# A change to a kernel

A Trainium2 kernel in raw Bass. Each change is traced through the code before it is run; then its result is given, and at the end why.

## The inputs

From the reference program:

~~~python
kernel_name = 'mk_early_fusion_embed_d1_tok_img768_r4_56ce98'
~~~

The reference program's inputs, by name, type and shape:

~~~text
x: float32 [8, 3, 96, 96]
x_txt: int32 [8, 128]
mask_BS_i1_0: int32 [8, 128]
L0_tok_conv_w: float32 [192, 3, 16, 16]
L0_tok_conv_b: float32 [192]
L0_tok_pos_table: float32 [1024, 192]
L0_txt_emb_word: float32 [8000, 192]
L0_txt_emb_pos: float32 [1024, 192]
L0_txt_emb_ln_s: float32 [192]
L0_txt_emb_ln_b: float32 [192]
L0_txt_Wq: float32 [4, 192, 192]
L0_txt_bq: float32 [4, 192]
L0_txt_Wk: float32 [4, 192, 192]
L0_txt_bk: float32 [4, 192]
L0_txt_Wv: float32 [4, 192, 192]
L0_txt_bv: float32 [4, 192]
L0_txt_Wo: float32 [4, 192, 192]
L0_txt_bo: float32 [4, 192]
L0_txt_ln1_s: float32 [4, 192]
L0_txt_ln1_b: float32 [4, 192]
L0_txt_W1: float32 [4, 192, 768]
L0_txt_b1: float32 [4, 768]
L0_txt_W2: float32 [4, 768, 192]
L0_txt_b2: float32 [4, 192]
L0_txt_ln2_s: float32 [4, 192]
L0_txt_ln2_b: float32 [4, 192]
L0_attn_w_q: float32 [192, 192]
L0_attn_w_k: float32 [192, 192]
L0_attn_w_v: float32 [192, 192]
L0_attn_w_o: float32 [192, 192]
L0_attn_b_o: float32 [192]
L0_ffn_in_weight: float32 [768, 192]
L0_ffn_in_bias: float32 [768]
L0_ffn_out_weight: float32 [768, 192]
~~~

## The kernel

This version passes the check below. Parts that the changes do not touch are left out, as marked.

~~~python
from contextlib import ExitStack
import numpy as np
import concourse.bass as bass
from concourse import mybir
F32 = mybir.dt.float32
F32R = mybir.dt.float32r
I32 = mybir.dt.int32
U32 = mybir.dt.uint32
ALU = mybir.AluOpType
ACT = mybir.ActivationFunctionType
AX_X = mybir.AxisListType.X
B, T, D, H, HD, L, FF = 8, 128, 192, 12, 16, 4, 768
IMG_SIDE, PATCH, CH = 96, 16, 3
NI = (IMG_SIDE // PATCH) ** 2
N = NI + T
NH = N // 2
KT, KD = 2, 96
HG, R, PADH = 3, 4, 32
QKP = HG * R * PADH
FC = FF // 128
PW = CH * PATCH * PATCH
PC = PW // 128
IT, IP = 4, 2 * NI
PAIRS = B // 2
STEPS = L * PAIRS
W = 64
VA = HD + 1
SCALE = 0.25
MASKED = -1e30
PADKEYS = W
EPS_TXT, EPS_JOINT = 1e-12, 1e-5
VOCAB = 8000
TS = 6
JG, JR = 4, 3
JS = 2 * JG
def program(nc, a_, out):
    ctx = ExitStack()
    with ctx:
        def sb(name, shape, dt=F32):
            return ctx.enter_context(nc.sbuf_tensor(name, shape, dt))
        def sem(name):
            return ctx.enter_context(nc.semaphore(name))
        def sems(name, n):
            return [sem(f"{name}{i}") for i in range(n)]
        joined = nc.dram_tensor("joined", (B, N, D), F32, kind="Internal").ap()
        qkv_dram = [nc.dram_tensor(f"{n}_dram", (B, N * D), F32, kind="Internal").ap() for n in "qkv"]
# ... lines 47 to 52 left out
        wo = sb("wo", [KD + 1, KT, D])
        w1 = sb("w1", [KD + 1, KT, FF])
        w2 = sb("w2", [128, FC, D])
# ... lines 56 to 77 left out
        hid = sb("hid", [128, STEPS + PAIRS, 2, D])
        free = hid[:].rearrange("p s u d -> p (s u d)")
        def borrowed(slot, n):
            return free[:, slot * 2 * D:slot * 2 * D + n]
# ... lines 82 to 86 left out
        hT = sb("hT", [KD + 1, KT, 2 * T])
# ... lines 88 to 92 left out
        va = sb("va", [128, 2, H, VA])
# ... lines 94 to 100 left out
        aT = sb("aT", [KD + 1, KT, 2 * T])
# ... lines 102 to 106 left out
        h1b = sb("h1b", [128, 2, D])
# ... lines 108 to 136 left out
        jn1 = sb("jn1", [NH, 2, D])
        jx1T = h1T[:, :, 0:2 * NH]
        jf = f[:, :, 0:2 * NH]
        jout = sb("jout", [NH, 2, D])
        bank = [ctx.enter_context(nc.psum_tensor(f"bank{i}", [128, 512], F32)) for i in range(8)]
        S_BANK, T_BANK, O_BANK, M_BANK = bank[0:2], bank[2:4], bank[4], bank[5:8]
        UP_AT, QK_AT = (0, 1, 2), (0, 1, 2)
        JUP_AT, JQ_AT, JK_AT = (1, 0), (2, 1), (0, 2)
        s_ids, s_embtab, s_mask, s_patches, s_conv, s_const = (sem(f"s_{n}_loaded") for n in (
            "ids", "embtab", "mask", "patches", "conv", "const"))
        s_jw = sem("s_joint_weights_loaded")
        s_words = sems("s_words_loaded", PAIRS)
        dma_w = {n: sem(f"s_dma_{n}") for n in ("wqkv", "wo", "ln1", "w1", "w2", "ln2")}
# ... lines 150 to 159 left out
        s_pair_in, s_hT_ps, s_hT = sem("s_pair_in"), sem("s_hT_psum"), sem("s_hT")
        s_qk_ps, s_kh, s_qk = sem("s_qk_psum"), sem("s_qk_high"), sem("s_qk_split")
        def qk(s, hg):
            return HG * s + hg + 1
        s_v_ps, s_va = sem("s_v_psum"), sem("s_va")
        s_score, s_masked, s_max, s_centred, s_prob, s_pT_ps, s_pT, s_pv = (sem(f"s_{n}") for n in (
            "score", "masked", "max", "centred", "prob", "pT_psum", "pT", "pv"))
        def group(s, i):
            return TS * s + i + 1
        s_norm = sems("s_norm", 3)
        s_att, s_aT_ps, s_aT, s_wo_ps = sem("s_att"), sem("s_aT_psum"), sem("s_aT"), sem("s_wo_psum")
        s_z = sems("s_z", 2)
        s_st, s_mv, s_ve, s_rs = sems("s_stats", 2), sems("s_mean_var", 2), sems("s_var_eps", 2), sems("s_rstd", 2)
        s_scl = sems("s_scaled", 2)
        s_h1, s_h1b, s_h1T_ps, s_h1T = sem("s_h1"), sem("s_h1_with_bias"), sem("s_h1T_psum"), sem("s_h1T")
        s_up, s_gelu, s_down = sems("s_up_psum", 3), sems("s_gelu", 3), sem("s_down_psum")
# ... lines 176 to 179 left out
        def sixth(n, i):
            return 6 * n + i + 1
# ... lines 182 to 189 left out
        def half_of(b, c):
            return 2 * b + c + 1
        def nth(b, i):
            return JS * b + i + 1
# ... lines 194 to 213 left out
            def load(name, l):
                if name == "w2":
                    sp.dma_start(w2[:], a_["w2"][bass.ds(l, 1)].rearrange("o (c p) d -> p (o c) d", p=128)).then_inc(dma_w[name], 16)
                    sp.dma_start(b2[:], a_["b2"][bass.ds(l, 1), :].partition_broadcast(128).rearrange("p o d -> p (o d)")).then_inc(dma_w[name], 16)
                elif name in ("ln1", "ln2"):
                    src = a_[name][bass.ds(l, 1)].rearrange("o a d -> (o a) d").partition_broadcast(128)
                    sp.dma_start({"ln1": ln1, "ln2": ln2}[name][:], src).then_inc(dma_w[name], 16)
                else:
                    dst = {"wqkv": wqkv, "wo": wo, "w1": w1}[name]
                    sp.dma_start(dst[:], a_[name][bass.ds(l, 1)].rearrange("o p k d -> (o p) k d")).then_inc(dma_w[name], 16)
# ... lines 224 to 243 left out
            def to_joined(p):
                sp.wait_ge(s_hid, STEPS + p + 1)
                for b in (2 * p, 2 * p + 1):
                    sp.dma_start(joined[b, NI:N], hid[:, STEPS + p, b % 2, :]).then_inc(s_img_stored, 16)
                sp.wait_ge(s_img_stored, 16 * (2 + 2 * p + 2))
                for b in (2 * p, 2 * p + 1):
                    sp.dma_start(x[:, b], joined[b].rearrange("(p u) d -> p u d", u=2)).then_inc(s_x, 16)
                sp.wait_ge(s_x, 32 * p + 32)
            def store_qkv(p):
                for u in range(2):
                    for j in range(3):
                        sp.wait_ge(s_qkv_sb, sixth(p, 3 * u + j))
                        sp.dma_start(qkv_dram[j][2 * p + u].rearrange("(p c) -> p c", c=2 * D),
                                     qkv[3 * u + j][:].rearrange("p u d -> p (u d)")).then_inc(s_qkv_stored[3 * u + j], 16)
            def load_heads(b):
                for j in range(3):
                    src = qkv_dram[j][bass.ds(b, 1), :].rearrange("o (h p c) -> p (o h) c", h=H, c=2 * HD)
                    sp.dma_start(raw[j].rearrange("p h u d -> p h (u d)"), src).then_inc(s_heads[j], 16)
# ... lines 262 to 275 left out
            def next_heads(b):
                sp.wait_ge(j_qdup, b + 1)
                sp.wait_ge(j_kdup, b + 1)
                sp.wait_ge(j_va, b + 1)
                load_heads(b + 1)
# ... lines 281 to 290 left out
        def _(pool):
# ... lines 292 to 309 left out
            for p in range(PAIRS):
                pool.wait_ge(s_e[2], p + 1)
                g.tensor_scalar(e_var[:, 2 * p:2 * p + 2], e_mv[:, 2 * p:2 * p + 2, 1], EPS_TXT, None, ALU.add).then_inc(s_evar, 1)
                pool.wait_ge(s_evar, p + 1)
                g.tensor_tensor(e_rstd[:, 2 * p:2 * p + 2], e_var[:, 2 * p:2 * p + 2], neg_half[:, 0:2], ALU.pow).then_inc(s_erstd, 1)
            g.memset(zeros[:], 0.0)
            g.memset(jva[:], 1.0).then_inc(s_pset, 1)
            def stage(s):
                pool.wait_ge(s_hid, s + 1)
                if not isinstance(s, int) or s > 0:
                    pool.wait_ge(s_hT_ps, s)
                g.tensor_copy(pair_in[:], hid[:, bass.ds(s, 1), :, :].rearrange("p o u d -> p (o u) d")).then_inc(s_pair_in, 1)
            def rstd(which, done):
                pool.wait_ge(s_mv[which], done)
                g.tensor_tensor(ve[which][:], mv[which][:, :, 1], eps[:, 0, :], ALU.add).then_inc(s_ve[which], 1)
                pool.wait_ge(s_ve[which], done)
                g.tensor_tensor(rs[which][:], ve[which][:], neg_half[:, 0:2], ALU.pow).then_inc(s_rs[which], 1)
            def centre_steps(s, lo, hi):
                for i in range(lo, hi):
                    u, hg = i // HG, i % HG
                    pool.wait_ge(s_max, group(s, i))
                    m = mx[:, u, R * hg:R * hg + R].unsqueeze(2).to_broadcast([128, R, T])
                    g.tensor_tensor(ps[i][:], ps[i][:], m, ALU.subtract).then_inc(s_centred, 1)
            def with_bias(y):
                pool.wait_ge(s_h1, y + 1)
                pool.wait_ge(ok_w["w2"], y + 1)
                pool.wait_ge(s_z[1], y + 1)
                g.tensor_tensor(h1b[:], h1[:], b2[:].unsqueeze(1).to_broadcast([128, 2, D]), ALU.add).then_inc(s_h1b, 1)
            def step(s, first=False, second=False, last=False):
                centre_steps(s, 2, 4)
                if not first:
                    rstd(0, s)
                centre_steps(s, 4, 5)
                if not first and not second:
                    rstd(1, s - 1)
                if not first:
                    with_bias(s - 1)
                centre_steps(s, 5, TS)
                if not last:
                    centre_steps(s + 1, 0, 2)
                if not last and (not isinstance(s, int) or s + 2 < STEPS):
                    stage(s + 2)
            stage(0)
            stage(1)
# ... lines 354 to 359 left out
            def x_rstd(p):
                for u in range(2):
                    pool.wait_ge(s_xmv[u], p + 1)
                    g.tensor_tensor(xve[u][:], xmv[u][:, :, 1], eps[0:NH, 1, :], ALU.add).then_inc(s_xve[u], 1)
                    pool.wait_ge(s_xve[u], p + 1)
                    g.tensor_tensor(xrs[u][:], xve[u][:], neg_half[0:NH, 0:2], ALU.pow).then_inc(s_xrs[u], 1)
# ... lines 366 to 376 left out
            def doubled(b, first):
                for j, (pad, done, used) in enumerate(((qpad, j_qdup, j_qT_ps), (kpad, j_kdup, j_kT_ps))):
                    pool.wait_ge(s_heads[j], 16 * b + 16)
                    if not first:
                        pool.wait_ge(used, 2 * b)
                    for u in range(2):
                        twice = raw[j][:, :, u, :].unsqueeze(2).to_broadcast([NH, H, 2, HD])
                        i = g.tensor_tensor(pad[:, u], twice, zeros[:].unsqueeze(1).unsqueeze(1).to_broadcast([NH, H, 2, HD]), ALU.add)
                    i.then_inc(done, 1)
            def values(b, first):
                pool.wait_ge(s_heads[2], 16 * b + 16)
                if not first:
                    pool.wait_ge(j_pv, JS * b)
                g.tensor_tensor(jva[:, :, :, 0:HD].rearrange("p u h d -> p h u d"), raw[2],
                                zeros[:].unsqueeze(1).unsqueeze(1).to_broadcast([NH, H, 2, HD]), ALU.add).then_inc(j_va, 1)
            def j_rstd(y):
                pool.wait_ge(j_mv, y + 1)
                g.tensor_tensor(xve[0][:], xmv[0][:, :, 1], eps[0:NH, 1, :], ALU.add).then_inc(j_ve, 1)
                pool.wait_ge(j_ve, y + 1)
                g.tensor_tensor(xrs[0][:], xve[0][:], neg_half[0:NH, 0:2], ALU.pow).then_inc(j_rs, 1)
# ... lines 397 to 406 left out
        @block.scalar
        def _(act):
            a = nc.scalar
            def qk_high(s, hg, first):
                act.wait_ge(s_qk_ps, qk(s, hg))
                if not first:
                    act.wait_ge(s_score, group(s - 1, HG + hg))
                ps_ = M_BANK[QK_AT[hg]]
                a.activation(q_hi[:, hg, :], ps_[:, 0:2 * T], ACT.Copy)
                for r in range(R):
                    rows_ = slice(PADH * r, PADH * r + PADH)
                    i = a.activation(k_hi[rows_, hg, :, r, :], ps_[rows_, 2 * T:4 * T].rearrange("p (u t) -> p u t", u=2), ACT.Copy)
                i.then_inc(s_kh, 1)
            def values(s, first):
                act.wait_ge(s_v_ps, s + 1)
                if not first:
                    act.wait_ge(s_pv, group(s - 1, TS - 1))
                a.activation(va[:, :, :, 0:HD], M_BANK[0][:, 0:2 * D].rearrange("p (u h d) -> p u h d", u=2, h=H), ACT.Copy).then_inc(s_va, 1)
            def transposed_attention(y, first):
                act.wait_ge(s_aT_ps, y + 1)
                if not first:
                    act.wait_ge(s_wo_ps, y)
                a.activation(aT[0:KD, :, :], M_BANK[1][0:KD, :].rearrange("p (k t) -> p k t", k=KT), ACT.Copy).then_inc(s_aT, 1)
            def gelu(y, c, first=False):
                act.wait_ge(s_up[c], y + 1)
                if c == 0 and not first:
                    act.wait_ge(s_down, y)
                a.activation(f[:, 2 * c:2 * c + 2, :], M_BANK[UP_AT[c]][:, :].rearrange("p (c t) -> p c t", c=2), ACT.Gelu).then_inc(s_gelu[c], 1)
            def prob(s, i):
                act.wait_ge(s_centred, group(s, i))
                a.activation(ps[i][:], ps[i][:], ACT.Exp, scale=SCALE).then_inc(s_prob, 1)
            def prob_T(s, i, first):
                act.wait_ge(s_pT_ps, group(s, i))
                if i >= 2:
                    act.wait_ge(s_pv, group(s, i - 2))
                elif not first:
                    act.wait_ge(s_pv, group(s - 1, i + TS - 2))
                a.activation(pT[i % 2][:], T_BANK[i % 2][:, :].rearrange("p (r t) -> p r t", r=R), ACT.Copy).then_inc(s_pT, 1)
            def step(s, first, second=False, last=False):
                if not first:
                    transposed_attention(s - 1, second)
                prob(s, 1)
                prob_T(s, 0, first)
                prob(s, 2)
                prob_T(s, 1, first)
                prob(s, 3)
                prob_T(s, 2, first)
                prob(s, 4)
                prob_T(s, 3, first)
                prob(s, 5)
                if not first:
                    gelu(s - 1, 0, second)
                prob_T(s, 4, first)
                if not first:
                    gelu(s - 1, 1)
                if not last:
                    qk_high(s + 1, 0, False)
                prob_T(s, 5, first)
                if not first:
                    gelu(s - 1, 2)
                if not last:
                    qk_high(s + 1, 1, False)
                    prob(s + 1, 0)
                    qk_high(s + 1, 2, False)
                    values(s + 1, False)
            act.wait_ge(s_vset, 1)
            act.wait_ge(s_pset, 1)
            for hg in range(HG):
# ... lines 475 to 483 left out
            def qkv_out(p, lo, hi, first=False):
                for i in range(lo, hi):
                    act.wait_ge(s_qkv_ps, sixth(p, i))
                    if not first:
                        act.wait_ge(s_qkv_stored[i], 16 * p)
                    a.activation(qkv[i][:], bank[2 + i % 3][0:NH, 0:2 * D].rearrange("p (h d) -> p h d", h=2), ACT.Copy).then_inc(s_qkv_sb, 1)
            qkv_out(0, 0, 6, True)
            qkv_out(1, 0, 3)
# ... lines 492 to 496 left out
            def j_transposed_attention(y, first):
                act.wait_ge(j_aT_ps, y + 1)
                if not first:
                    act.wait_ge(j_wo_ps, y)
                a.activation(jaT[0:KD, :, :], M_BANK[2][0:KD, 0:4 * NH].rearrange("p (k t) -> p k t", k=KT), ACT.Copy).then_inc(j_aT, 1)
            def j_q_high(b, first):
                for c in range(2):
                    act.wait_ge(j_qT_ps, half_of(b, c))
                    if c == 0 and not first:
                        act.wait_ge(j_score, nth(b - 1, JS - 1))
                    a.activation(jq_hi[:, 2 * c:2 * c + 2, :], M_BANK[JQ_AT[c]][0:JR * PADH, 0:4 * NH].rearrange("p (g t) -> p g t", g=2),
                                 ACT.Copy).then_inc(j_qh, 1)
            def j_k_high(b, c):
                act.wait_ge(j_kT_ps, half_of(b, c))
                for r in range(JR):
                    rows_ = slice(PADH * r, PADH * r + PADH)
                    i = a.activation(jk_hi[rows_, 2 * c:2 * c + 2, r, :], M_BANK[JK_AT[c]][rows_, 0:4 * NH].rearrange("p (g t) -> p g t", g=2), ACT.Copy)
                i.then_inc(j_kh, 1)
            def j_prob(b, i):
                act.wait_ge(j_centred, nth(b, i))
                a.activation(jps[i % 4], jps[i % 4], ACT.Exp, scale=SCALE).then_inc(j_prob_s, 1)
            def j_prob_T(b, i, first):
                act.wait_ge(j_pT_ps, nth(b, i))
                if i >= 2 or not first:
                    act.wait_ge(j_pv, JS * b + i - 1)
                a.activation(jpT[i % 2], T_BANK[i % 2][0:NH, 0:JR * 2 * NH].rearrange("p (r k t) -> p r k t", r=JR, k=2), ACT.Copy).then_inc(j_pT, 1)
            def j_gelu_of(y, c, first=False):
                act.wait_ge(j_up[c], y + 1)
                if c == 0 and not first:
                    act.wait_ge(j_down, y)
                a.activation(jf[:, 3 * c:3 * c + 3, :], M_BANK[JUP_AT[c]][:, 0:6 * NH].rearrange("p (c t) -> p c t", c=3), ACT.Gelu).then_inc(j_gelu[c], 1)
# ... lines 528 to 570 left out
        def _(dve):
# ... lines 572 to 612 left out
            for c in range(2):
                dve.wait_ge(s_img_ps[c], 1)
                v.tensor_tensor(img[:, 2 * c:2 * c + 2, :], bank[c][0:IP, 0:2 * D].rearrange("p (c d) -> p c d", c=2),
                                img_pos[:].unsqueeze(1).to_broadcast([IP, 2, D]), ALU.add).then_inc(s_img[c], 1)
            def hT_copy(s, first):
                dve.wait_ge(s_hT_ps, s + 1)
                if not first:
                    dve.wait_ge(s_v_ps, s)
                v.tensor_copy(hT[0:KD, :, :], M_BANK[2][0:KD, :].rearrange("p (k t) -> p k t", k=KT)).then_inc(s_hT, 1)
            def qk_split(s, hg):
                ps_ = M_BANK[QK_AT[hg]]
                dve.wait_ge(s_kh, qk(s, hg))
                v.scalar_tensor_tensor(qT[:, hg, :], q_hi[:, hg, :].bitcast(F32), low_rows[:, 0:1], ps_[:, 0:2 * T], ALU.mult, ALU.add)
                for r in range(R):
                    rows_ = slice(PADH * r, PADH * r + PADH)
                    i = v.tensor_tensor(k_lo[rows_, hg, :, r, :], ps_[rows_, 2 * T:4 * T].rearrange("p (u t) -> p u t", u=2),
                                        k_hi[rows_, hg, :, r, :].bitcast(F32), ALU.subtract)
                i.then_inc(s_qk, 1)
            def mask_and_max(s, i, first):
                u, hg = i // HG, i % HG
                dve.wait_ge(s_score, group(s, i))
                if not first:
                    dve.wait_ge(s_pT_ps, group(s - 1, i))
                m = mask[:, bass.ds(s, 1), u, :].to_broadcast([128, R, T])
                v.tensor_tensor(ps[i][:], S_BANK[i % 2][:, :].rearrange("p (r t) -> p r t", r=R), m, ALU.add).then_inc(s_masked, 1)
                dve.wait_ge(s_masked, group(s, i))
                v.tensor_reduce(mx[:, u, R * hg:R * hg + R], ps[i][:], AX_X, ALU.max).then_inc(s_max, 1)
            def padded_keys(s):
                dve.wait_ge(s_max, group(s, TS - 1))
                v.tensor_scalar(pad_sum[:], mx[:], 0.5 * MASKED, float(PADKEYS), ALU.is_lt, ALU.mult).then_inc(s_norm[0], 1)
            def normalise(s, first):
                dve.wait_ge(s_norm[0], s + 1)
                dve.wait_ge(s_pv, group(s, TS - 1))
                o = O_BANK[:, 0:2 * H * VA].rearrange("p (u h d) -> p u h d", u=2, h=H)
                v.tensor_tensor(den[:], o[:, :, :, HD], pad_sum[:], ALU.add).then_inc(s_norm[1], 1)
                dve.wait_ge(s_norm[1], s + 1)
                v.reciprocal(rden[:], den[:]).then_inc(s_norm[2], 1)
# ... lines 650 to 652 left out
                v.tensor_tensor(att[:].rearrange("p u (h d) -> p (u h) d", h=H),
                                O_BANK[:, 0:2 * H * VA].rearrange("p (u h d) -> p (u h) d", u=2, h=H)[:, :, 0:HD],
                                rden[:].rearrange("p u h -> p (u h)").unsqueeze(2).to_broadcast([128, 2 * H, HD]), ALU.mult).then_inc(s_att, 1)
            def residual_stats(w, y, ps_, other):
                z = (z1, z2)[w]
                i = v.tensor_tensor(z[:], ps_[:, 0:2 * D].rearrange("p (u d) -> p u d", u=2), other, ALU.add)
                i.then_inc(s_z[w], 1)
                dve.wait_ge(s_z[w], y + 1 + w)
                for u in range(2):
                    i = v.bn_stats(st[w][:, u, :], z[:, u, :])
                i.then_inc(s_st[w], 1)
                dve.wait_ge(s_st[w], y + 1)
                v.memset(tick[:], 0.0)
                for u in range(2):
                    i = v.bn_aggr(mv[w][:, u, :], st[w][:, u, :])
                i.then_inc(s_mv[w], 1)
            def centred_and_scaled(w, y, ln):
                z, n_ = (z1, z2)[w], (n1, n2)[w]
                dve.wait_ge(s_mv[w], y + 1)
                dve.wait_ge(ok_w[("ln1", "ln2")[w]], y + 1)
                for u in range(2):
                    i = v.scalar_tensor_tensor(n_[:, u, :], z[:, u, :], mv[w][:, u, 0:1], ln[:, 0, :], ALU.subtract, ALU.mult)
                i.then_inc(s_scl[w], 1)
            def divided_and_shifted(w, y, ln, dst, done):
                n_ = (n1, n2)[w]
                dve.wait_ge(s_scl[w], y + 1)
                dve.wait_ge(s_rs[w], y + 1)
                for u in range(2):
                    i = v.scalar_tensor_tensor(dst(u), n_[:, u, :], rs[w][:, u:u + 1], ln[:, 1, :], ALU.mult, ALU.add)
                i.then_inc(done, 1)
            def first_sum(y):
                dve.wait_ge(s_wo_ps, y + 1)
                residual_stats(0, y, M_BANK[0], hid[:, bass.ds(y, 1), :, :].rearrange("p o u d -> p (o u) d"))
            def first_norm(y, first):
                centred_and_scaled(0, y, ln1)
                if not first:
                    dve.wait_ge(s_h1T_ps, y)
                    dve.wait_ge(s_h1b, y)
                divided_and_shifted(0, y, ln1, lambda u: h1[:, u, :], s_h1)
            def h1T_copy(y, first):
                dve.wait_ge(s_h1T_ps, y + 1)
                if not first:
                    dve.wait_ge(s_up[2], y)
                v.tensor_copy(h1T[0:KD, :, :], M_BANK[1][0:KD, :].rearrange("p (k t) -> p k t", k=KT)).then_inc(s_h1T, 1)
            def second_sum(y):
                dve.wait_ge(s_down, y + 1)
                dve.wait_ge(s_h1b, y + 1)
                residual_stats(1, y, M_BANK[2], h1b[:])
            def second_norm(y):
                centred_and_scaled(1, y, ln2)
                divided_and_shifted(1, y, ln2, lambda u: hid[:, bass.ds(y + PAIRS, 1), u, :].rearrange("p o d -> p (o d)"), s_hid)
            def step(s, first, second=False, last=False):
                mask_and_max(s, 2, first)
                mask_and_max(s, 3, first)
                if not first:
                    first_sum(s - 1)
                    first_norm(s - 1, second)
                mask_and_max(s, 4, first)
                if not first and not second:
                    second_sum(s - 2)
                if not first:
                    h1T_copy(s - 1, second)
                mask_and_max(s, 5, first)
                padded_keys(s)
                if not first and not second:
                    second_norm(s - 2)
                if not last:
                    hT_copy(s + 1, False)
                    qk_split(s + 1, 0)
                    mask_and_max(s + 1, 0, False)
                    qk_split(s + 1, 1)
                else:
                    for u in range(2):
                        x_stats(u, u, 0)
                normalise(s, first)
                if not last:
                    mask_and_max(s + 1, 1, False)
                    qk_split(s + 1, 2)
            def x_stats(u, b, n):
                for h in range(2):
                    i = v.bn_stats(xst[u][:, h, :], x[:, bass.ds(b, 1), h, :].rearrange("p o d -> p (o d)"))
                i.then_inc(s_xst[u], 1)
                dve.wait_ge(s_xst[u], n + 1)
                v.memset(tick[:], 0.0)
                for h in range(2):
                    i = v.bn_aggr(xmv[u][:, h, :], xst[u][:, h, :])
                i.then_inc(s_xmv[u], 1)
            def x_apply(u, b, n, first):
                dve.wait_ge(s_xmv[u], n + 1)
                dve.wait_ge(s_xrs[u], n + 1)
                if not first:
                    dve.wait_ge(s_xT_ps[u], n)
                for h in range(2):
                    i = v.tensor_scalar(xn[u][:, h, :], x[:, bass.ds(b, 1), h, :].rearrange("p o d -> p (o d)"),
                                        xmv[u][:, h, 0:1], xrs[u][:, h:h + 1], ALU.subtract, ALU.mult)
                i.then_inc(s_xn[u], 1)
            def x_T(u, n, first):
                dve.wait_ge(s_xT_ps[u], n + 1)
                if not first:
                    dve.wait_ge(s_qkv_ps, sixth(n - 1, 3 * u + 2))
                v.tensor_copy(xT[u][:], bank[u][0:KD, 0:4 * NH].rearrange("p (k t) -> p k t", k=KT)).then_inc(s_xT[u], 1)
            def x_pair(n):
                for u in range(2):
                    dve.wait_ge(s_x, 32 * n + 32)
                    x_stats(u, 2 * n + u, n)
                for u in range(2):
                    x_apply(u, 2 * n + u, n, False)
                for u in range(2):
                    x_T(u, n, False)
            hT_copy(0, True)
            for hg in range(HG):
                qk_split(0, hg)
                if hg < 2:
                    mask_and_max(0, hg, True)
            step(0, True)
            step(1, False, second=True)
            with dve.Fori(2, STEPS - 1) as s:
                step(s, False)
            dve.wait_ge(s_x, 32)
            step(STEPS - 1, False, last=True)
# ... lines 773 to 792 left out
            def j_q_split(b):
                for c in range(2):
                    dve.wait_ge(j_qh, half_of(b, c))
                    v.scalar_tensor_tensor(jqT[:, 2 * c:2 * c + 2, :], jq_hi[:, 2 * c:2 * c + 2, :].bitcast(F32), low_rows[0:JR * PADH, 0:1],
                                           M_BANK[JQ_AT[c]][0:JR * PADH, 0:4 * NH].rearrange("p (g t) -> p g t", g=2), ALU.mult, ALU.add).then_inc(j_qT, 1)
            def j_k_split(b, c):
                dve.wait_ge(j_kh, half_of(b, c))
                for r in range(JR):
                    rows_ = slice(PADH * r, PADH * r + PADH)
                    i = v.tensor_tensor(jk_lo[rows_, 2 * c:2 * c + 2, r, :], M_BANK[JK_AT[c]][rows_, 0:4 * NH].rearrange("p (g t) -> p g t", g=2),
                                        jk_hi[rows_, 2 * c:2 * c + 2, r, :].bitcast(F32), ALU.subtract)
                i.then_inc(j_kl, 1)
            def j_centre(b, i, first):
                dve.wait_ge(j_score, nth(b, i))
                s_ = S_BANK[i % 2][0:NH, 0:JR * 2 * NH].rearrange("p (r t) -> p r t", r=JR)
                v.tensor_reduce(jmx[:, i, :], s_, AX_X, ALU.max).then_inc(j_max, 1)
                dve.wait_ge(j_max, JS * b + i + 1)
                if i >= 4:
                    dve.wait_ge(j_pT_ps, nth(b, i - 4))
                elif not first:
                    dve.wait_ge(j_pT_ps, nth(b - 1, i + JS - 4))
                v.tensor_tensor(jps[i % 4], s_, jmx[:, i, :].unsqueeze(2).to_broadcast([NH, JR, 2 * NH]), ALU.subtract).then_inc(j_centred, 1)
# ... lines 815 to 838 left out
            def j_norm(y, first):
                dve.wait_ge(j_mv, y + 1)
                dve.wait_ge(j_rs, y + 1)
                if not first:
                    dve.wait_ge(j_x1T_ps, y)
                for h in range(2):
                    i = v.tensor_scalar(jn1[:, h, :], jz1[:, h, :], xmv[0][:, h, 0:1], xrs[0][:, h:h + 1], ALU.subtract, ALU.mult)
                i.then_inc(j_n1, 1)
            def j_x1T_copy(y, first):
                dve.wait_ge(j_x1T_ps, y + 1)
                if not first:
                    dve.wait_ge(j_up[1], y)
                v.tensor_copy(jx1T[0:KD, :, :], M_BANK[2][0:KD, 0:4 * NH].rearrange("p (k t) -> p k t", k=KT)).then_inc(j_x1T, 1)
            def j_second_sum(y, first):
                dve.wait_ge(j_down, y + 1)
                if not first:
                    dve.wait_ge(s_stored, 16 * y)
                v.tensor_tensor(jout[:], M_BANK[1][0:NH, 0:2 * D].rearrange("p (h d) -> p h d", h=2), jz1[:], ALU.add).then_inc(j_out, 1)
# ... lines 857 to 895 left out
        def _(pe):
# ... lines 897 to 908 left out
            def transposed(src, dst, n, done):
                for k in range(KT):
                    for u in range(2):
                        i = t.transpose(dst[0:KD, (2 * k + u) * n:(2 * k + u + 1) * n], src[:, u, k * KD:(k + 1) * KD], ident[0:n, 0:n])
                i.then_inc(done, 1)
            def kdim(k):
                return KD + k
            def project_in(s, y=None):
                pe.wait_ge(s_pair_in, s + 1)
                if y is not None:
                    pe.wait_ge(s_z[1], y + 2)
                transposed(pair_in, M_BANK[2], T, s_hT_ps)
            def project_qk(s, hg, y=None):
                if hg == 0:
                    pe.wait_ge(s_hT, s + 1)
                    pe.wait_ge(ok_w["wqkv"], s + 1)
                if y is not None:
                    pe.wait_ge(s_gelu[hg], y + 1)
                for j in range(2):
                    c = j * QKP + hg * 128
                    for k in range(KT):
                        i = t.matmul(M_BANK[QK_AT[hg]][:, j * 2 * T:(j + 1) * 2 * T], wqkv[0:kdim(k), k, c:c + 128],
                                     hT[0:kdim(k), k, :], start=(k == 0), stop=(k == 1))
                i.then_inc(s_qk_ps, 1)
            def project_v(s):
                pe.wait_ge(s_qk, qk(s, 0))
                for u in range(2):
                    for k in range(KT):
                        i = t.matmul(M_BANK[0][:, u * D:(u + 1) * D], hT[0:kdim(k), k, u * T:(u + 1) * T],
                                     wqkv[0:kdim(k), k, 2 * QKP:2 * QKP + D], start=(k == 0), stop=(k == 1))
                i.then_inc(s_v_ps, 1)
            def score(s, i, first):
                u, hg = i // HG, i % HG
                if u == 0:
                    pe.wait_ge(s_qk, qk(s, hg))
                if i >= 2:
                    pe.wait_ge(s_masked, group(s, i - 2))
                elif not first:
                    pe.wait_ge(s_masked, group(s - 1, i + TS - 2))
                for part, keys in enumerate((k_hi, k_lo)):
                    m = t.matmul(S_BANK[i % 2][:, :], qT[:, hg, u * T:(u + 1) * T], keys[:, hg, u, :, :].rearrange("p r t -> p (r t)"),
                                 start=(part == 0), stop=(part == 1))
                m.then_inc(s_score, 1)
            def transpose_probs(s, i):
                pe.wait_ge(s_prob, group(s, i))
                for r in range(R):
                    m = t.transpose(T_BANK[i % 2][:, r * T:(r + 1) * T], ps[i][:, r, :], ident[:])
                m.then_inc(s_pT_ps, 1)
            def weigh(s, i, first):
                u, hg = i // HG, i % HG
                if i == 0:
                    pe.wait_ge(s_va, s + 1)
                    if not first:
                        pe.wait_ge(s_att, s)
                pe.wait_ge(s_pT, group(s, i))
                for r in range(R):
                    h = R * hg + r
                    m = t.matmul(O_BANK[:, (u * H + h) * VA:(u * H + h + 1) * VA], pT[i % 2][:, r, :], va[:, u, h, :], start=True, stop=True)
                m.then_inc(s_pv, 1)
            def transpose_attention(y, last=False):
                pe.wait_ge(s_att, y + 1)
                if not last:
                    pe.wait_ge(s_qk, qk(y + 1, 1))
                transposed(att, M_BANK[1], T, s_aT_ps)
            def project_out(y, last=False):
                pe.wait_ge(s_aT, y + 1)
                pe.wait_ge(ok_w["wo"], y + 1)
                if not last:
                    pe.wait_ge(s_va, y + 2)
                for u in range(2):
                    for k in range(KT):
                        i = t.matmul(M_BANK[0][:, u * D:(u + 1) * D], aT[0:kdim(k), k, u * T:(u + 1) * T], wo[0:kdim(k), k, :],
                                     start=(k == 0), stop=(k == 1))
                i.then_inc(s_wo_ps, 1)
            def mlp_in(y):
                pe.wait_ge(s_h1, y + 1)
                transposed(h1, M_BANK[1], T, s_h1T_ps)
            def mlp_up(y, c):
                if c == 2:
                    pe.wait_ge(s_z[1], y + 1)
                if c == 0:
                    pe.wait_ge(s_h1T, y + 1)
                    pe.wait_ge(ok_w["w1"], y + 1)
                for q in range(2):
                    m = 2 * c + q
                    for k in range(KT):
                        i = t.matmul(M_BANK[UP_AT[c]][:, q * 2 * T:(q + 1) * 2 * T], w1[0:kdim(k), k, m * 128:(m + 1) * 128],
                                     h1T[0:kdim(k), k, :], start=(k == 0), stop=(k == 1))
                i.then_inc(s_up[c], 1)
            def mlp_down(y, u):
                if u == 0:
                    for c in range(3):
                        pe.wait_ge(s_gelu[c], y + 1)
                    pe.wait_ge(ok_w["w2"], y + 1)
                    if isinstance(y, int) and y >= STEPS - 2:
                        pass
                    else:
                        pe.wait_ge(s_qk, qk(y + 2, 2))
                for c in range(FC):
                    i = t.matmul(M_BANK[2][:, u * D:(u + 1) * D], f[:, c, u * T:(u + 1) * T], w2[:, c, :], start=(c == 0), stop=(c == FC - 1))
                if u == 1:
                    i.then_inc(s_down, 1)
            def step(s, first=False, second=False, last=False):
                y = None if first else s - 1
                z = None if first or second else s - 2
                score(s, 2, first)
                if y is not None:
                    transpose_attention(y)
                transpose_probs(s, 0)
                score(s, 3, first)
                if y is not None:
                    project_out(y)
                weigh(s, 0, first)
                transpose_probs(s, 1)
                score(s, 4, first)
                if z is not None:
                    mlp_down(z, 0)
                weigh(s, 1, first)
                transpose_probs(s, 2)
                score(s, 5, first)
                if z is not None:
                    mlp_down(z, 1)
                weigh(s, 2, first)
                if y is not None:
                    mlp_in(y)
                transpose_probs(s, 3)
                weigh(s, 3, first)
                if y is not None:
                    mlp_up(y, 0)
                if not last:
                    project_in(s + 1, z)
                transpose_probs(s, 4)
                if y is not None:
                    mlp_up(y, 1)
                if not last:
                    project_qk(s + 1, 0, y)
                weigh(s, 4, first)
                transpose_probs(s, 5)
                if y is not None:
                    mlp_up(y, 2)
                if not last:
                    project_qk(s + 1, 1, y)
                    score(s + 1, 0, False)
                weigh(s, 5, first)
                if not last:
                    project_qk(s + 1, 2, y)
                    score(s + 1, 1, False)
                    project_v(s + 1)
            project_in(0)
            for hg in range(HG):
                project_qk(0, hg)
            score(0, 0, True)
            score(0, 1, True)
            project_v(0)
# ... lines 1063 to 1067 left out
            def j_transpose(n, u, first):
                pe.wait_ge(s_xn[u], n + 1)
                if first:
                    pe.wait_ge(s_masked, group(STEPS - 1, TS - 2 + u))
                transposed(xn[u], bank[u], NH, s_xT_ps[u])
            def j_project(n, u, first):
                pe.wait_ge(s_xT[u], n + 1)
                if first and u == 0:
                    pe.wait_ge(s_pT, group(STEPS - 1, TS - 1))
                    pe.wait_ge(s_att, STEPS)
                for j in range(3):
                    if not (first and u == 0):
                        pe.wait_ge(s_qkv_sb, 6 * n + 3 * u + j - 2)
                    for h in range(2):
                        for k in range(KT):
                            i = t.matmul(bank[2 + j][0:NH, h * D:(h + 1) * D], xT[u][:, k, h * NH:(h + 1) * NH],
                                         jwqkv[:, k, j * D:(j + 1) * D], start=(k == 0), stop=(k == 1))
                    i.then_inc(s_qkv_ps, 1)
            pe.wait_ge(s_jw, 64)
            for u in range(2):
                j_transpose(0, u, True)
            transpose_attention(STEPS - 1, last=True)
            j_project(0, 0, True)
            project_out(STEPS - 1, last=True)
            for u in range(2):
                mlp_down(STEPS - 2, u)
            j_project(0, 1, True)
            mlp_in(STEPS - 1)
# ... lines 1096 to 1109 left out
            pe.wait_ge(s_qkv_sb, 6 * PAIRS)
            pe.wait_ge(s_z[1], STEPS + 1)
            pe.wait_ge(s_xT[0], PAIRS)
            pe.wait_ge(s_xT[1], PAIRS)
            def j_queries(b, y=None):
                pe.wait_ge(j_qdup, b + 1)
                for c in range(2):
                    if c == 1 and y is not None:
                        pe.wait_ge(j_gelu[0], y + 1)
                    split_heads(qpad, c, M_BANK[JQ_AT[c]], j_qT_ps)
            def j_keys(b, y=None):
                pe.wait_ge(j_kdup, b + 1)
                for c in range(2):
                    if c == 1:
                        pe.wait_ge(j_qT, half_of(b, 0))
                    elif y is not None:
                        pe.wait_ge(j_gelu[1], y + 1)
                    split_heads(kpad, c, M_BANK[JK_AT[c]], j_kT_ps)
            def split_heads(pad, c, dst, done):
                for g in range(2):
                    for h in range(2):
                        h0 = JR * (2 * c + g)
                        i = t.transpose(dst[0:JR * PADH, (2 * g + h) * NH:(2 * g + h + 1) * NH],
                                        pad[:, h, h0:h0 + JR].rearrange("p r c d -> p (r c d)"), ident[0:NH, 0:NH])
                i.then_inc(done, 1)
            def j_transpose_attention(y, last=False):
                pe.wait_ge(j_att, y + 1)
                if not last:
                    pe.wait_ge(j_kl, half_of(y + 1, 1))
                transposed(jatt, M_BANK[2], NH, j_aT_ps)
            def j_project_out(y):
                pe.wait_ge(j_aT, y + 1)
                for h in range(2):
                    for k in range(KT):
                        i = t.matmul(M_BANK[0][0:NH, h * D:(h + 1) * D], jaT[0:kdim(k), k, h * NH:(h + 1) * NH], jwo[0:kdim(k), k, :],
                                     start=(k == 0), stop=(k == 1))
                i.then_inc(j_wo_ps, 1)
            def j_mlp_in(y):
                pe.wait_ge(j_n1, y + 1)
                transposed(jn1, M_BANK[2], NH, j_x1T_ps)
# ... lines 1150 to 1183 left out
            def j_transpose_probs(b, i):
                pe.wait_ge(j_prob_s, nth(b, i))
                for r in range(JR):
                    for k in range(2):
                        m = t.transpose(T_BANK[i % 2][0:NH, (2 * r + k) * NH:(2 * r + k + 1) * NH], jps[i % 4][:, r, k * NH:(k + 1) * NH], ident[0:NH, 0:NH])
                m.then_inc(j_pT_ps, 1)
# ... lines 1190 to 1262 left out
def kernel(**inputs):
# ... lines 1264 to 1266 left out
    def tiles(w, bias=None):
        o = np.zeros((KD + 1, KT, w.shape[1]), w.dtype)
        o[0:KD] = w.reshape(KT, KD, -1).transpose(1, 0, 2)
        if bias is not None:
            o[KD, 1] = bias
        return o
    def heads(w):
        o = w.reshape(w.shape[:-1] + (H, HD))
        return np.concatenate([o, o], -1).reshape(w.shape[:-1] + (QKP,))
    def txt(n):
        return g["L0_txt_" + n]
# ... lines 1278 to 1294 left out
        "wo": np.stack([tiles(txt("Wo")[l], txt("bo")[l]) for l in range(L)]),
# ... lines 1296 to 1307 left out
    aps = {k[3:]: nc.dram_tensor(k, v.shape, mybir.dt.from_np(v.dtype), kind="ExternalInput").ap() for k, v in arrays.items()}
    out = nc.dram_tensor("out", (B, N, D), F32, kind="ExternalOutput").ap()
# ... lines 1310 to 1313 left out
~~~

## The check

Each version is built for the chip and then run in the instruction-level simulator with its race detector on. The run must end, and the outputs must be finite and agree with the reference within bounds. A version can fail by a data race, a semaphore race, a deadlock, NaN or inf, wrong values, a read of memory that it has not written, or a refusal by the build. The simulator fills memory that was never written with NaN and refuses most reads of bytes that still belong to an earlier tile. The race detector takes semaphore waits and drains, with what follows from them, as order. Queue order serves between TensorE's matmuls and transposes, except in the row-tile case below; on another engine it does not order a compute instruction's write after an earlier compute instruction's read, whatever the distance. It also counts as data races, when nothing orders them, two engines on one PSUM bank and 32-partition quadrant, reads included; two matmuls from different row tiles of one tiling mode into one bank and quadrant; and two Pool instructions in which different Q7 cores both read or both write the same 16 partitions, the cores being counted from each operand's start partition. A wait on an engine's compute instruction covers its earlier compute instructions. Most reads of SBUF or PSUM bytes last written under another tensor's name are refused, padding included.

## Change 1, to the kernel above

~~~diff
--- before.py
+++ after.py
@@ -140,7 +140,7 @@
         jout = sb("jout", [NH, 2, D])
         bank = [ctx.enter_context(nc.psum_tensor(f"bank{i}", [128, 512], F32)) for i in range(8)]
         S_BANK, T_BANK, O_BANK, M_BANK = bank[0:2], bank[2:4], bank[4], bank[5:8]
-        UP_AT, QK_AT = (0, 1, 2), (0, 1, 2)
+        UP_AT, QK_AT = (0, 2, 1), (1, 0, 0)
         JUP_AT, JQ_AT, JK_AT = (1, 0), (2, 1), (0, 2)
         s_ids, s_embtab, s_mask, s_patches, s_conv, s_const = (sem(f"s_{n}_loaded") for n in (
             "ids", "embtab", "mask", "patches", "conv", "const"))
@@ -326,7 +326,7 @@
                 g.tensor_tensor(rs[which][:], ve[which][:], neg_half[:, 0:2], ALU.pow).then_inc(s_rs[which], 1)
             def centre_steps(s, lo, hi):
                 for i in range(lo, hi):
-                    u, hg = i // HG, i % HG
+                    hg, u = i // 2, i % 2
                     pool.wait_ge(s_max, group(s, i))
                     m = mx[:, u, R * hg:R * hg + R].unsqueeze(2).to_broadcast([128, R, T])
                     g.tensor_tensor(ps[i][:], ps[i][:], m, ALU.subtract).then_inc(s_centred, 1)
@@ -342,9 +342,9 @@
                 centre_steps(s, 4, 5)
                 if not first and not second:
                     rstd(1, s - 1)
+                centre_steps(s, 5, TS)
                 if not first:
                     with_bias(s - 1)
-                centre_steps(s, 5, TS)
                 if not last:
                     centre_steps(s + 1, 0, 2)
                 if not last and (not isinstance(s, int) or s + 2 < STEPS):
@@ -410,7 +410,7 @@
             def qk_high(s, hg, first):
                 act.wait_ge(s_qk_ps, qk(s, hg))
                 if not first:
-                    act.wait_ge(s_score, group(s - 1, HG + hg))
+                    act.wait_ge(s_score, group(s - 1, 2 * hg + 1))
                 ps_ = M_BANK[QK_AT[hg]]
                 a.activation(q_hi[:, hg, :], ps_[:, 0:2 * T], ACT.Copy)
                 for r in range(R):
@@ -421,7 +421,7 @@
                 act.wait_ge(s_v_ps, s + 1)
                 if not first:
                     act.wait_ge(s_pv, group(s - 1, TS - 1))
-                a.activation(va[:, :, :, 0:HD], M_BANK[0][:, 0:2 * D].rearrange("p (u h d) -> p u h d", u=2, h=H), ACT.Copy).then_inc(s_va, 1)
+                a.activation(va[:, :, :, 0:HD], M_BANK[2][:, 0:2 * D].rearrange("p (u h d) -> p u h d", u=2, h=H), ACT.Copy).then_inc(s_va, 1)
             def transposed_attention(y, first):
                 act.wait_ge(s_aT_ps, y + 1)
                 if not first:
@@ -456,16 +456,17 @@
                 prob(s, 5)
                 if not first:
                     gelu(s - 1, 0, second)
+                if not last:
+                    qk_high(s + 1, 0, False)
                 prob_T(s, 4, first)
                 if not first:
                     gelu(s - 1, 1)
                 if not last:
-                    qk_high(s + 1, 0, False)
+                    qk_high(s + 1, 1, False)
                 prob_T(s, 5, first)
                 if not first:
                     gelu(s - 1, 2)
                 if not last:
-                    qk_high(s + 1, 1, False)
                     prob(s + 1, 0)
                     qk_high(s + 1, 2, False)
                     values(s + 1, False)
@@ -629,7 +630,7 @@
                                         k_hi[rows_, hg, :, r, :].bitcast(F32), ALU.subtract)
                 i.then_inc(s_qk, 1)
             def mask_and_max(s, i, first):
-                u, hg = i // HG, i % HG
+                hg, u = i // 2, i % 2
                 dve.wait_ge(s_score, group(s, i))
                 if not first:
                     dve.wait_ge(s_pT_ps, group(s - 1, i))
@@ -682,7 +683,7 @@
                 i.then_inc(done, 1)
             def first_sum(y):
                 dve.wait_ge(s_wo_ps, y + 1)
-                residual_stats(0, y, M_BANK[0], hid[:, bass.ds(y, 1), :, :].rearrange("p o u d -> p (o u) d"))
+                residual_stats(0, y, M_BANK[2], hid[:, bass.ds(y, 1), :, :].rearrange("p o u d -> p (o u) d"))
             def first_norm(y, first):
                 centred_and_scaled(0, y, ln1)
                 if not first:
@@ -697,7 +698,7 @@
             def second_sum(y):
                 dve.wait_ge(s_down, y + 1)
                 dve.wait_ge(s_h1b, y + 1)
-                residual_stats(1, y, M_BANK[2], h1b[:])
+                residual_stats(1, y, M_BANK[0], h1b[:])
             def second_norm(y):
                 centred_and_scaled(1, y, ln2)
                 divided_and_shifted(1, y, ln2, lambda u: hid[:, bass.ds(y + PAIRS, 1), u, :].rearrange("p o d -> p (o d)"), s_hid)
@@ -712,12 +713,13 @@
                     second_sum(s - 2)
                 if not first:
                     h1T_copy(s - 1, second)
+                if not last:
+                    hT_copy(s + 1, False)
                 mask_and_max(s, 5, first)
                 padded_keys(s)
                 if not first and not second:
                     second_norm(s - 2)
                 if not last:
-                    hT_copy(s + 1, False)
                     qk_split(s + 1, 0)
                     mask_and_max(s + 1, 0, False)
                     qk_split(s + 1, 1)
@@ -762,8 +764,8 @@
             hT_copy(0, True)
             for hg in range(HG):
                 qk_split(0, hg)
-                if hg < 2:
-                    mask_and_max(0, hg, True)
+            mask_and_max(0, 0, True)
+            mask_and_max(0, 1, True)
             step(0, True)
             step(1, False, second=True)
             with dve.Fori(2, STEPS - 1) as s:
@@ -916,29 +918,34 @@
             def project_in(s, y=None):
                 pe.wait_ge(s_pair_in, s + 1)
                 if y is not None:
-                    pe.wait_ge(s_z[1], y + 2)
+                    pe.wait_ge(s_z[0], y + 1)
                 transposed(pair_in, M_BANK[2], T, s_hT_ps)
             def project_qk(s, hg, y=None):
                 if hg == 0:
                     pe.wait_ge(s_hT, s + 1)
                     pe.wait_ge(ok_w["wqkv"], s + 1)
-                if y is not None:
-                    pe.wait_ge(s_gelu[hg], y + 1)
+                if hg == 0 and y is not None:
+                    pe.wait_ge(s_h1T, y + 1)
+                if hg == 1 and y is not None:
+                    pe.wait_ge(s_gelu[0], y + 1)
+                if hg == 2:
+                    pe.wait_ge(s_qk, qk(s, 1))
                 for j in range(2):
                     c = j * QKP + hg * 128
                     for k in range(KT):
                         i = t.matmul(M_BANK[QK_AT[hg]][:, j * 2 * T:(j + 1) * 2 * T], wqkv[0:kdim(k), k, c:c + 128],
                                      hT[0:kdim(k), k, :], start=(k == 0), stop=(k == 1))
                 i.then_inc(s_qk_ps, 1)
-            def project_v(s):
-                pe.wait_ge(s_qk, qk(s, 0))
+            def project_v(s, y=None):
+                if y is not None:
+                    pe.wait_ge(s_gelu[1], y + 1)
                 for u in range(2):
                     for k in range(KT):
-                        i = t.matmul(M_BANK[0][:, u * D:(u + 1) * D], hT[0:kdim(k), k, u * T:(u + 1) * T],
+                        i = t.matmul(M_BANK[2][:, u * D:(u + 1) * D], hT[0:kdim(k), k, u * T:(u + 1) * T],
                                      wqkv[0:kdim(k), k, 2 * QKP:2 * QKP + D], start=(k == 0), stop=(k == 1))
                 i.then_inc(s_v_ps, 1)
             def score(s, i, first):
-                u, hg = i // HG, i % HG
+                hg, u = i // 2, i % 2
                 if u == 0:
                     pe.wait_ge(s_qk, qk(s, hg))
                 if i >= 2:
@@ -955,7 +962,7 @@
                     m = t.transpose(T_BANK[i % 2][:, r * T:(r + 1) * T], ps[i][:, r, :], ident[:])
                 m.then_inc(s_pT_ps, 1)
             def weigh(s, i, first):
-                u, hg = i // HG, i % HG
+                hg, u = i // 2, i % 2
                 if i == 0:
                     pe.wait_ge(s_va, s + 1)
                     if not first:
@@ -965,10 +972,12 @@
                     h = R * hg + r
                     m = t.matmul(O_BANK[:, (u * H + h) * VA:(u * H + h + 1) * VA], pT[i % 2][:, r, :], va[:, u, h, :], start=True, stop=True)
                 m.then_inc(s_pv, 1)
-            def transpose_attention(y, last=False):
+            def transpose_attention(y):
                 pe.wait_ge(s_att, y + 1)
-                if not last:
-                    pe.wait_ge(s_qk, qk(y + 1, 1))
+                if isinstance(y, int) and y == 0:
+                    pe.wait_ge(s_qk, qk(1, 0))
+                else:
+                    pe.wait_ge(s_gelu[2], y)
                 transposed(att, M_BANK[1], T, s_aT_ps)
             def project_out(y, last=False):
                 pe.wait_ge(s_aT, y + 1)
@@ -977,18 +986,21 @@
                     pe.wait_ge(s_va, y + 2)
                 for u in range(2):
                     for k in range(KT):
-                        i = t.matmul(M_BANK[0][:, u * D:(u + 1) * D], aT[0:kdim(k), k, u * T:(u + 1) * T], wo[0:kdim(k), k, :],
+                        i = t.matmul(M_BANK[2][:, u * D:(u + 1) * D], aT[0:kdim(k), k, u * T:(u + 1) * T], wo[0:kdim(k), k, :],
                                      start=(k == 0), stop=(k == 1))
                 i.then_inc(s_wo_ps, 1)
             def mlp_in(y):
                 pe.wait_ge(s_h1, y + 1)
                 transposed(h1, M_BANK[1], T, s_h1T_ps)
-            def mlp_up(y, c):
-                if c == 2:
-                    pe.wait_ge(s_z[1], y + 1)
+            def mlp_up(y, c, s=None):
                 if c == 0:
                     pe.wait_ge(s_h1T, y + 1)
                     pe.wait_ge(ok_w["w1"], y + 1)
+                    pe.wait_ge(s_z[1], y + 1)
+                if c == 1 and s is not None:
+                    pe.wait_ge(s_hT, s + 1)
+                if c == 2 and s is not None:
+                    pe.wait_ge(s_qk, qk(s, 0))
                 for q in range(2):
                     m = 2 * c + q
                     for k in range(KT):
@@ -1005,7 +1017,7 @@
                     else:
                         pe.wait_ge(s_qk, qk(y + 2, 2))
                 for c in range(FC):
-                    i = t.matmul(M_BANK[2][:, u * D:(u + 1) * D], f[:, c, u * T:(u + 1) * T], w2[:, c, :], start=(c == 0), stop=(c == FC - 1))
+                    i = t.matmul(M_BANK[0][:, u * D:(u + 1) * D], f[:, c, u * T:(u + 1) * T], w2[:, c, :], start=(c == 0), stop=(c == FC - 1))
                 if u == 1:
                     i.then_inc(s_down, 1)
             def step(s, first=False, second=False, last=False):
@@ -1031,29 +1043,30 @@
                 weigh(s, 2, first)
                 if y is not None:
                     mlp_in(y)
+                if not last:
+                    project_in(s + 1, y)
                 transpose_probs(s, 3)
                 weigh(s, 3, first)
+                nxt = None if last else s + 1
                 if y is not None:
                     mlp_up(y, 0)
                 if not last:
-                    project_in(s + 1, z)
+                    project_qk(s + 1, 0, y)
                 transpose_probs(s, 4)
                 if y is not None:
-                    mlp_up(y, 1)
-                if not last:
-                    project_qk(s + 1, 0, y)
+                    mlp_up(y, 1, nxt)
                 weigh(s, 4, first)
+                if not last:
+                    project_qk(s + 1, 1, y)
+                    score(s + 1, 0, False)
                 transpose_probs(s, 5)
                 if y is not None:
-                    mlp_up(y, 2)
-                if not last:
-                    project_qk(s + 1, 1, y)
-                    score(s + 1, 0, False)
+                    mlp_up(y, 2, nxt)
                 weigh(s, 5, first)
                 if not last:
+                    score(s + 1, 1, False)
                     project_qk(s + 1, 2, y)
-                    score(s + 1, 1, False)
-                    project_v(s + 1)
+                    project_v(s + 1, y)
             project_in(0)
             for hg in range(HG):
                 project_qk(0, hg)
@@ -1086,7 +1099,7 @@
             pe.wait_ge(s_jw, 64)
             for u in range(2):
                 j_transpose(0, u, True)
-            transpose_attention(STEPS - 1, last=True)
+            transpose_attention(STEPS - 1)
             j_project(0, 0, True)
             project_out(STEPS - 1, last=True)
             for u in range(2):
~~~

### Trace

1. Diff hunks in order.
- `UP_AT` becomes (0,2,1) and `QK_AT` (1,0,0), both indexing `M_BANK`, called M0, M1 and M2 here.
- Pool: group i becomes hg=i//2, u=i%2, and `with_bias` moves after `centre_steps(s,5,TS)`.
- ACT: `qk_high` waits on group 2*hg+1, `values` reads M2, and `qk_high(s+1,0)` and `qk_high(s+1,1)` move earlier.
- DVE: same regrouping, `first_sum` reads M2, `second_sum` reads M0, `hT_copy(s+1)` precedes mask 5, and the first two masks follow all three initial splits.
- PE: v and wo write M2, and down writes M0. New waits use s_z[0], s_h1T, s_gelu, s_hT and s_qk. The step is reordered and the tail call is adapted.

2. PE order in a middle step s, with y=s-1 and z=s-2:
 score2, attention transpose M1, tp0, score3, wo M2, weigh0, tp1, score4, down(z,0) M0, weigh1, tp2, score5, down(z,1) M0, weigh2, h1 transpose M1, `project_in(s+1)` M2, tp3, weigh3, up0 M0, qk0 M1, tp4, up1 M2, weigh4, qk1 M0, score(s+1,0), tp5, up2 M1, weigh5, score(s+1,1), qk2 M0, v M2.

3. Is M0 guarded at each handover?
- down(z) follows qk2 of step s and waits `qk(y + 2, 2)`, which is qk(s,2).
- up0 follows down and waits `s_z[1], y + 1`. `dve.wait_ge(s_z[w], y + 1 + w)` shows that second_sum(k) leaves s_z[1] at k+2, so y+1=z+2 means second_sum(z) has read M0.
- qk1 waits gelu[0] at y+1.
- qk2 waits qk(s,1) under its own s. DVE's split waits s_kh, so ACT's read is covered too.
 Every M0 handover has a wait.

4. M1.
- The attention transpose follows up2 of z and waits `s_gelu[2], y`, where gelu(z,2) gives z+1=y.
- The h1 transpose follows ACT's read, covered by `s_aT` in `project_out`.
- qk0 waits s_h1T at y+1, so `h1T_copy` is finished.
- up2 waits `qk(s, 0)` with s=nxt, which is qk_split(s+1,0).
 For y=0 no gelu has run. The last user is qk0 of step 1, and the special branch waits qk(1,0). Inside the Fori y is not an int, so the gelu branch is taken.

5. M2.
- wo follows v and waits s_va at y+2, the count of values(s).
- `project_in` waits s_z[0] at y+1, so first_sum(y) has read.
- up1 waits s_hT at nxt+1=s+2, the count hT_copy(s+1) gives.
- v waits gelu[1] at y+1.
 The lost `s_z[1], y + 2` wait guarded down's old bank, and down is now in M0.

6. First trips. Initial order is project_in M2, qk0 M1, qk1 M0, qk2 M0 after qk(0,1), score0, score1, v M2. v overwrites hT's bank, already read because qk0 waited s_hT. In step 0, project_in(1) has no y wait, but weigh(0,0) waited s_va 1. qk0 reuses M1 after score(0,0) waited qk(0,0). qk1 reuses M0 after score(0,4) waited qk(0,2). v(1) follows qk0's s_hT 2 wait. In step 1, up0 follows qk2 in M0, and score(1,4) waited qk(1,2).

7. Can the start deadlock? qk2 needs split(0,1) before PE issues score0. DVE now runs all splits before its first mask, so that edge is free. ACT's initial body is left out. The printed header is `for hg in range(HG):`, and the verdict does not rest on guessing its body.

8. Does the steady step deadlock?
- DVE: mask2, mask3, first_sum, first_norm, mask4, second_sum, h1T_copy, hT_copy, mask5, padded_keys, second_norm, split0, mask(s+1,0), split1, normalise, mask(s+1,1), split2.
- hT_copy needs project_in, which needs first_sum's s_z[0] and pair_in at s+2. Pool staged that at the end of step s-1. PE reaches it after score5, so mask5 is not starved.
- ACT prob5 needs mask5. gelu0 then needs up0, and qk_high0 needs qk0, which PE issues before tp4 and weigh4. pT4 follows.
- gelu1 and qk_high1 need up1 and qk1, both issued before weigh5, which needs pT5.
- up2 and score(s+1,0) need split0, which needs only qk_high0 and second_norm.
- second_norm(z) needs rstd(1,s-1), which Pool issues after centre4.
- qk2 needs split1, which follows mask(s+1,0), whose score is already issued. normalise needs weigh5, issued before qk2.
- ACT prob(s+1,0) needs Pool's centre after with_bias(y), whose h1 and s_z[1] at y+1 are already due.
 No cycle appears.

9. Is regrouping consistent? Pool, DVE mask, PE score and PE weigh all use i//2 and i%2. `prob`, `prob_T` and `transpose_probs` index their buffers by i, not by hg or u. Score 2hg waits qk(s,hg), and 2hg+1 follows on PE. k_hi, k_lo and qT of hg are last read by score 2hg+1, exactly what `group(s - 1, 2 * hg + 1)` waits for. DVE's k_lo and qT writes follow s_kh.

10. Is mx overwritten too soon? mask(s+1,i) waits pT_ps(s,i), so Pool's centre is past. The DVE read in padded_keys precedes the wait on s_masked(s+1,i), a later DVE increment covering it.

11. SBUF reuse.
- hT_copy(s+1) waits s_v_ps at s+1, and project_v(s) is hT's last reader.
- h1T_copy waits s_up[2] at y, and up2 is still last.
- f's rewrite waits s_down at y.
- h1b's rewrite waits s_z[1] at y+1, after second_sum(z). first_norm still waits s_h1b.
- va waits pv of the last group.
 The O_BANK groups change order, but each is a lone start=True matmul. The Trainium skill's PSUM page says first_mm clears bits, not data, so finished sums stay.

12. Tail.
- In step 15, up1 has no s_hT wait, but M2's reader first_sum(14) precedes the awaited s_h1. up2 follows h1T_copy.
- transpose_attention(15) waits gelu[2] at 15, which also covers gelu(14,1), so project_out(15) may take M2.
- down(14) waits all gelus.
- The joint phase waits s_z[1] at 17, past second_sum(15) on M0. M1 and M2 were last read by gelus that down(15) awaits.
 The lines placing up(15) and the DVE tail are left out. up0 now needs second_sum(14), whose down(14) PE has issued.

13. Legality: the operands keep their shapes. The widest M output is 512 fp32, one 2 KiB bank. ACT and DVE may read PSUM, and Pool gains no PSUM operand.

14. The riskiest new access is qk2 overwriting qk1 in M0, closed by `pe.wait_ge(s_qk, qk(s, 1))`. Residual risk lies in left-out ACT start and tail order. The forecast is a pass.

Verdict before the run: it passes the check (chance of passing: 86 in 100).

### Result

The version passed the check.

## Why change 1 passed

A near version failed with a data race:

~~~text
PsumBankConflict: PSUM bank conflict (core 0): PE WRITE(bank6) and the earlier Activation READ(bank6) both use PSUM bank 6, partitions 0-31, and nothing orders them: the earlier instruction is Activation instruction #508 and engine PE is only synchronized with Activation instructions through #507.
Prior Instruction I-871 : ACT Activation wait:S[s_up_psum2]>=15 out=[dt.float32@f_set+1024:[[1536, 128], [1, 512]]] in=[dt.float32@bank6_set:[[512, 128], [1, 512]], 0, 1, 0] func=ActivationFunctionType.Gelu  update:S[s_gelu2]++1
[cut]
~~~

From that version to this one:

~~~diff
--- before.py
+++ after.py
@@ -973,11 +973,10 @@
                     m = t.matmul(O_BANK[:, (u * H + h) * VA:(u * H + h + 1) * VA], pT[i % 2][:, r, :], va[:, u, h, :], start=True, stop=True)
                 m.then_inc(s_pv, 1)
-            def transpose_attention(y, last=False):
+            def transpose_attention(y):
                 pe.wait_ge(s_att, y + 1)
-                if not last:
-                    if not isinstance(y, int) or y > 0:
-                        pe.wait_ge(s_gelu[2], y)
-                    else:
-                        pe.wait_ge(s_qk, qk(1, 0))
+                if isinstance(y, int) and y == 0:
+                    pe.wait_ge(s_qk, qk(1, 0))
+                else:
+                    pe.wait_ge(s_gelu[2], y)
                 transposed(att, M_BANK[1], T, s_aT_ps)
             def project_out(y, last=False):
@@ -1101,5 +1100,5 @@
             for u in range(2):
                 j_transpose(0, u, True)
-            transpose_attention(STEPS - 1, last=True)
+            transpose_attention(STEPS - 1)
             j_project(0, 0, True)
             project_out(STEPS - 1, last=True)
~~~

The easiest break is the attention transpose of the last pair into `M_BANK[1]`, after the loop. With `UP_AT` at (0, 2, 1), `M_BANK[1]` (bank6) holds the output of `mlp_up(14, 2)`, which ACT reads in `gelu(14, 2)`. ACT's `step` issues that gelu after `prob_T(s, 5, first)`.

The wait `s_att, y + 1` covers ACT only through that last `prob_T`: `normalise` waits for `s_pv`, and `weigh` for `s_pT`. In the earlier kernel bank6 held chunk 1, and `gelu(s - 1, 1)` precedes `prob_T(s, 5, first)`, so `s_att` was enough and `last=True` could skip the extra wait.

Here `transpose_attention(STEPS - 1)` takes the else branch, `pe.wait_ge(s_gelu[2], y)` with y = 15, exactly the count `gelu(14, 2)` gives.

The near version skipped this under `if not last:`. Its message names an Activation read of bank6 with `wait:S[s_up_psum2]>=15` and `update:S[s_gelu2]++1`, which is `gelu(14, 2)`, #508, with PE synchronized only through #507. The PE instruction is not named; the differing lines make it likely the tail transpose.

The deciding rule is that PE and ACT on one PSUM bank and quadrant need an order. The message gives it, and the Trainium skill's PSUM page calls such a collision a hardware error.

The trace in hindsight. The forecast was right. Step 12 decided it: "transpose_attention(15) waits gelu[2] at 15" is the wait the near version lacked. Step 4 had set out the same guard for middle trips, and the `qk(1, 0)` wait that stands in its place for y = 0.

Step 13 is false in "The widest M output is 512 fp32": the widest single output into an M bank is 2 * T = 256 fp32 columns, and two of them fill the 512. Legality is unaffected.

Steps 7 and 12 rested partly on left-out lines, the start of ACT and the tails of PE and DVE. The pass settles those doubts for the simulator. The waits counted in steps 3 to 6 agree with the code.

To carry over. When PSUM banks are reassigned among pipelined stages, recheck the peeled last trip: a call that skips a wait there may have relied on another semaphore that covers the old reader's place in its engine's queue but not the new reader's.
